# A change to a kernel

A Trainium2 kernel in Tile for eight cores. Each change is traced through the code before it is run; then its result is given, and at the end why.

## The inputs

From the reference program:

~~~python
kernel_name = 'mk_hybrid_d1_jaxref_r8_8fa225'
~~~

The reference program's inputs, by name, type and shape, before any split over the cores:

~~~text
L0_attn_a_hidden_states: bfloat16 [4, 512, 128]
L0_attn_a_ln1_g: bfloat16 [128]
L0_attn_a_ln1_b: bfloat16 [128]
L0_attn_a_wq: bfloat16 [128, 128]
L0_attn_a_bq: bfloat16 [128]
L0_attn_a_wk: bfloat16 [128, 128]
L0_attn_a_bk: bfloat16 [128]
L0_attn_a_wv: bfloat16 [128, 128]
L0_attn_a_bv: bfloat16 [128]
L0_attn_a_wproj: bfloat16 [128, 128]
L0_attn_a_bproj: bfloat16 [128]
L0_attn_a_ln2_g: bfloat16 [128]
L0_attn_a_ln2_b: bfloat16 [128]
L0_attn_a_w1: bfloat16 [128, 512]
L0_attn_a_b1: bfloat16 [512]
L0_attn_a_w2: bfloat16 [512, 128]
L0_attn_a_b2: bfloat16 [128]
L0_attn_b_Wq: bfloat16 [128, 128]
L0_attn_b_bq: bfloat16 [128]
L0_attn_b_Wk: bfloat16 [128, 128]
L0_attn_b_bk: bfloat16 [128]
L0_attn_b_Wv: bfloat16 [128, 128]
L0_attn_b_bv: bfloat16 [128]
L0_attn_b_Wo: bfloat16 [128, 128]
L0_attn_b_bo: bfloat16 [128]
L0_ffn_W1: bfloat16 [8, 512, 128]
L0_ffn_W2: bfloat16 [8, 128, 512]
L0_ffn_Wr: bfloat16 [8, 128]
~~~

## The kernel

This version passes the check below. Lines that stand in the diff are not repeated here, as marked.

~~~python
import numpy as np
import ml_dtypes
import concourse.bass as bass
import concourse.tile as tile
from concourse import mybir
BF = mybir.dt.bfloat16
F32 = mybir.dt.float32
AF = mybir.ActivationFunctionType
OP = mybir.AluOpType
AX = mybir.AxisListType
ET = mybir.EngineType
EPS = 1e-5
NK = 320
NQ = 288
def input_shard_spec():
    return {"L0_attn_a_hidden_states": (("core_a", "core_b"), None, None)}
def _bf(a):
    return np.asarray(a, np.float32).astype(ml_dtypes.bfloat16)
def _constants():
    p = np.arange(128)
    ident = np.eye(128, dtype=np.float32)
    mask4 = ((p[None, None, :] // 8) % 4 == np.arange(4)[None, :, None]) * np.ones((128, 1, 1))
    neg = -(p[:, None] % 32 == np.arange(32)[None, :]).astype(np.float32)
    blk = (p[:, None] // 32 == p[None, :] // 32).astype(np.float32)
    mones = (np.arange(32)[None, :] // 8 == p[:, None] // 32).astype(np.float32)
    real = (p[:, None] % 32 >= 16).astype(np.float32)
    mask_k = ((p[:, None] // 8) % 4 == np.arange(4)[None, :]).astype(np.float32)
# ... lines 28 to 34 stand in the diff
    pm = np.concatenate(
# ... lines 36 to 41 stand in the diff
        for g in list(gens):
            try:
                next(g)
            except StopIteration:
                gens.remove(g)
def kernel(tc, ins, outs):
    nc = tc.nc
    out = outs[0]
    A = lambda n: ins["L0_attn_a_" + n]
    B = lambda n: ins["L0_attn_b_" + n]
    FF = lambda n: ins["L0_ffn_" + n]
    pack, f32s, pm_np = _constants()
    pack_d = nc.inline_tensor(pack, name="pack_consts")
    f32_d = nc.inline_tensor(f32s, name="f32_consts")
    pm_d = nc.inline_tensor(pm_np, name="pm_consts")
    x = A("hidden_states")[0]
    PE, ACT, DVE, POOL = nc.tensor, nc.scalar, nc.vector, nc.gpsimd
    sc = float(8.0**-0.5)
    with (
# ... lines 61 to 67 stand in the diff
    ):
        bank = lambda i: pp.tile([128, 512], F32, name="b%d" % i)
        mm = lambda o, l, r, s=False, e=False, **k: PE.matmul(
            o, l, r, start=s, stop=e, skip_group_check=True, **k
        )
        bc = lambda v, n=128: v.broadcast_to([128, n])
        def load(eng, src, shape, nm, dt=BF):
            t = wp.tile(shape, dt, name=nm)
            eng.dma_start(out=t[:], in_=src)
            return t
        def col(eng, src, nm):
            t = wp.tile([128, 1], BF, name=nm)
            with nc.allow_non_contiguous_dma(reason="bias column"):
# ... lines 81 to 151 stand in the diff
        DVE.tensor_scalar(wkg[:], wk[:], ln1g[:], None, OP.mult)
        DVE.tensor_scalar(wqg[:], wq[:], ln1g[:], None, OP.mult)
# ... lines 154 to 165 stand in the diff
        mm(xtp[:, 128:256], xh[:, 1, :], P0)
# ... lines 167 to 206 stand in the diff
                for h in range(4):
                    mm(
# ... lines 209 to 353 stand in the diff
            m_ = rp.tile([128, 2], F32, name="mv2")
            DVE.bn_aggr(out=m_[:], in_=st[:])
            DVE.tensor_scalar(m_[:, 1:2], m_[:, 1:2], EPS, None, OP.add)
            yield
            r_ = rp.tile([128, 1], F32, name="rstd")
            POOL.tensor_tensor(r_[:], m_[:, 1:2], nhalf[:], OP.pow)
            yield
            h_ = rp.tile([128, 128], BF, name="xhat")
            DVE.tensor_scalar(h_[:], src, m_[:, 0:1], r_[:], OP.subtract, OP.mult)
            yield
            mm(tp, h_[:], ident, s=True, e=True)
            yield
            DVE.tensor_copy(dst, tp)
            if extra is not None:
                ACT.activation(extra[0], extra[1], AF.Copy)
# ... lines 369 to 390 stand in the diff
            for c in range(4):
                mm(R[a][:, 0:128], gT[:, a, 128 * c : 128 * c + 128], w2[:, c, :], e=(c == 3))
# ... lines 393 to 403 stand in the diff
            mm(lgp, src, wrT[:], s=True, e=True)
            m8 = rp.tile([128, 8], F32, name="m8")
            th = rp.tile([128, 4], F32, name="th")
            t2 = rp.tile([128, 8], F32, name="t2")
            gg = rp.tile([128, 8], F32, name="gg")
            DVE.max(out=m8[:], in_=lgp)
            DVE.tensor_tensor(th[:, 0:1], m8[:, 0:1], m8[:, 1:2], OP.subtract)
            ACT.activation(th[:, 1:2], th[:, 0:1], AF.Tanh, scale=0.5)
            DVE.tensor_scalar(th[:, 2:3], th[:, 1:2], -0.5, 0.5, OP.mult, OP.add)
            DVE.tensor_scalar(gg[:], lgp, m8[:, 1:2], th[:, 2:3], OP.is_ge, OP.mult)
# ... lines 414 to 420 stand in the diff
                if k < len(seq):
                    a, e = seq[k]
                    z = bank(ZB[k % 3])
                    for c in range(4):
                        o = 512 * e + 128 * c
                        mm(z[:, 128 * c : 128 * c + 128], W1T[:, 0, o : o + 128], xTs(a), s=True, e=True)
                    h = hp.tile([128, 512], BF, name="h")
                    ACT.activation(h[:], z[:], AF.Silu)
                    hs[k] = h
                if k >= 2:
                    a, e = seq[k - 2]
                    y = bank(YB[k % 3])
                    for c in range(4):
                        mm(
                            y[:, 0:128], hs[k - 2][:, 128 * c : 128 * c + 128], W2T[:, c, 128 * e : 128 * e + 128],
                            s=(c == 0), e=(c == 3),
                        )
                    dst = outs_(a) if e == 7 else Xs(a)
# ... lines 439 to 467 stand in the diff
        def split(a):
            POOL.tensor_copy(hl[a][:, 0, :], X[:, a, :])
            POOL.tensor_tensor(hl[a][:, 1, :], X[:, a, :], hl[a][:, 0, :], OP.subtract)
        with tc.collective(
            replica_groups=[list(range(8))], shared_outs=[halo[:], every[0][:], every[1][:]], sems=3
        ) as cc:
            tq = {1: bank(3)}
            ch1 = ln_T(
                X[:, 1, :], tq[1][:, 0:128], x2T[:, 128:256], "b", extra=(hsend[:], tq[1][:, 64:128])
            )
            nx = lambda: next(ch1, None)
            def send_halo():
# ... lines 480 to 487 stand in the diff
            tT = ap.tile([128, 2, 128], BF, name="tT")
            VO = ap.tile([128, 4, 128], BF, name="VO")
            PT = ap.tile([128, 2, 256], BF, name="PT")
            X4 = ap.tile([128, 2, 128], F32, name="X4")
            x3T = ap.tile([128, 2, 128], BF, name="x3T")
            spb = {1: bank(5), 0: bank(6)}
            vob = bank(7)
# ... lines 495 to 501 stand in the diff
            mm(spb[1][:, 64:256], tT[:, 1, :], x2T[:, 128:320], s=True)
            tq0 = bank(4)
            for _ in ln_T(X[:, 0, :], tq0[:, 0:128], x2T[:, 0:128], "b"):
                pass
            split(0)
            mm(spb[1][:, 0:64], tT[:, 1, :], x2T[:, 64:128], e=True)
            t_proj(0, tb1[:, 128:256])
            mm(spb[0][:, 0:192], tT[:, 0, :], x2T[:, 0:192], s=True, e=True)
            mm(vob[:, 256:384], x2T[:, 64:192], Mvo)
            mm(vob[:, 0:128], x2T[:, 0:128], Mvo)
# ... lines 512 to 533 stand in the diff
                x3 = x3b[a][:, 0:128]
                mm(x3, bc(Bo[:]), ident, s=True)
                mm(x3, bc(Bv[:]), Wo[:])
                mm(x3, perm, hl[a][:, 0, :])
# ... lines 538 to 547 stand in the diff
                mm(pb[:, 0:128], Pw[a][:, 1, 0:128], perm)
                mm(pb[:, 128:256], Pw[a][:, 1, 128:256], perm, e=(nw == 2))
                if nw == 3:
                    mm(pb[:, 128:256], Pw[a][:, 2, 128:256], perm, e=True)
# ... lines 552 to 580 stand in the diff
~~~

## The check

Each version is built for the chip and then run in the instruction-level simulator with its race detector on. The run must end, and the outputs must be finite and agree with the reference within bounds. A version can fail by a data race, a semaphore race, a deadlock, NaN or inf, wrong values, a read of memory that it has not written, or a refusal by the build. The simulator fills memory that was never written with NaN and refuses most reads of bytes that still belong to an earlier tile. Tile gives a tile its slot at its first write; tiles of one tag take their slots in the order in which the code first writes them, while other ready work may be reordered; a deadlock over slots is found when the kernel is built.

## Change 1, to the kernel above

~~~diff
--- before.py
+++ after.py
@@ -28,7 +28,11 @@
     pack = np.concatenate([ident, mask4.reshape(128, 512), neg, mones, mones * real, blk], axis=1)
     tau = np.arange(NQ) - 16
     alpha = np.where(tau < 16, 1.0, ((tau - 16) % 32) / 31.0).reshape(9, 32)
-    aw = np.stack([1.0 - alpha, alpha], axis=1).reshape(1, -1)
+    aw = np.zeros((1, 512), np.float32)
+    for b in range(9):
+        qs = {0: slice(16, 32), 8: slice(0, 16)}.get(b, slice(0, 32))
+        for w in range(2):
+            aw[0, ucol(b, w) : ucol(b, w) + uw(b)] = alpha[b, qs] if w else 1.0 - alpha[b, qs]
     f32s = np.concatenate([mask_k, real, np.broadcast_to(aw, (128, aw.shape[1]))], axis=1).astype(np.float32)
     rev = ident[::-1]
     zero = np.zeros((128, 128), np.float32)
@@ -36,6 +40,23 @@
         [np.concatenate([ident, zero, ident], 1), np.concatenate([zero, rev, rev], 1)], axis=0
     )
     return _bf(pack), f32s, _bf(pm)
+def uw(b):
+    return 16 if b in (0, 8) else 32
+def ucol(b, w):
+    return 16 * w if b == 0 else 32 + 64 * (b - 1) + 32 * w if b < 8 else 480 + 16 * w
+ROUNDS = (((0, 1, 2, 3, 8), ((0, 224), (480, 512))), ((4, 5, 6, 7), ((224, 480),)))
+def dcol(r, u):
+    return u - 224 if r else u if u <= 224 else u - 256
+def pieces(r):
+    o, res = 0, []
+    for lo, hi in ROUNDS[r][1]:
+        for c in range(10):
+            u0 = max(lo, ucol(c - 1, 1) if c else 0)
+            u1 = min(hi, ucol(c + 1, 0) + uw(c + 1) if c < 8 else 512)
+            if u0 < u1:
+                res.append((c, u0, u1, o))
+                o += u1 - u0
+    return res, o
 def interleave(*gens):
     gens = list(gens)
     while gens:
@@ -61,7 +82,7 @@
         tc.sbuf_pool(name="w", bufs=1) as wp,
         tc.sbuf_pool(name="act", bufs=1) as ap,
         tc.sbuf_pool(name="rot", bufs=4) as rp,
-        tc.sbuf_pool(name="ex", bufs=4) as ep,
+        tc.sbuf_pool(name="ex", bufs=8) as ep,
         tc.sbuf_pool(name="hid", bufs=4) as hp,
         tc.psum_pool(name="ps", bufs=1) as pp,
         tc.manual_schedule(engines={ET.PE, ET.Activation, ET.DVE, ET.Pool, ET.SP}),
@@ -81,71 +102,76 @@
                 eng.dma_start(out=t[:], in_=src.rearrange("(n p) -> p n", p=128))
             return t
         SP = nc.sync
+        zero = wp.tile([128, 512], BF, name="zero")
+        DVE.memset(zero[:], 0.0)
         xr = ap.tile([128, 4, 128], BF, name="xr")
         xv = x.rearrange("(a p) d -> p a d", p=128)
         SP.dma_start(out=xr[:, 0:2, :], in_=xv[:, 0:2, :])
-        ACT.dma_start(out=xr[:, 2:4, :], in_=xv[:, 2:4, :])
+        SP.dma_start(out=xr[:, 2:4, :], in_=xv[:, 2:4, :])
+        ACT.preload_act_table_set("natural_log_exp_and_others")
+        wk = load(ACT, A("wk")[:, :], [128, 128], "wk")
+        wq = load(ACT, A("wq")[:, :], [128, 128], "wq")
         pk = load(ACT, pack_d[:, :], [128, pack.shape[1]], "pk")
+        ln1g = col(POOL, A("ln1_g"), "ln1g")
+        ln1b = col(POOL, A("ln1_b"), "ln1b")
+        bq = col(POOL, A("bq"), "bq")
         half = SP.partition_id() % 2
         pm = wp.tile([128, 384], BF, name="pm")
         SP.dma_start(out=pm[:], in_=pm_d[bass.ds(half * 128, 128), :])
         P0, P1, perm = pm[:, 0:128], pm[:, 128:256], pm[:, 256:384]
-        wk = load(ACT, A("wk")[:, :], [128, 128], "wk")
-        ln1g = col(ACT, A("ln1_g"), "ln1g")
-        wq = load(ACT, A("wq")[:, :], [128, 128], "wq")
-        ln1b = col(ACT, A("ln1_b"), "ln1b")
-        bq = col(ACT, A("bq"), "bq")
+        wv = load(SP, A("wv")[:, :], [128, 128], "wv")
         mk = load(SP, f32_d[:, 0:5], [128, 5], "mk", F32)
-        wv = load(SP, A("wv")[:, :], [128, 128], "wv")
         bv = col(SP, A("bv"), "bv")
         wproj = load(SP, A("wproj")[:, :], [128, 128], "wproj")
+        aw = load(SP, f32_d[:, 5 : 5 + 512], [128, 512], "aw", F32)
         bproj = col(SP, A("bproj"), "bproj")
         b2 = col(SP, A("b2"), "b2")
+        w1 = load(SP, A("w1")[:, :], [128, 512], "w1")
+        ln2g = col(SP, A("ln2_g"), "ln2g")
         ln2b = col(SP, A("ln2_b"), "ln2b")
-        w1 = load(SP, A("w1")[:, :], [128, 512], "w1")
         b1 = load(SP, A("b1").rearrange("(o f) -> o f", o=1), [1, 512], "b1")
-        ln2g = col(SP, A("ln2_g"), "ln2g")
-        aw = load(SP, f32_d[:, 5 : 5 + 576], [128, 576], "aw", F32)
+        Wq, Wk, Wv, Wo = (load(SP, B(n)[:, :], [128, 128], "B" + n) for n in ("Wq", "Wk", "Wv", "Wo"))
+        Bq = col(SP, B("bq"), "Bbq")
         wr = load(SP, FF("Wr")[:, :], [8, 128], "wr")
         w2 = load(SP, A("w2")[:, :].rearrange("(c p) d -> p c d", p=128), [128, 4, 128], "w2")
-        Wq, Wk, Wv, Wo = (load(SP, B(n)[:, :], [128, 128], "B" + n) for n in ("Wq", "Wk", "Wv", "Wo"))
-        Bq, Bv, Bo = (col(SP, B(n), "B" + n) for n in ("bq", "bv", "bo"))
         W1T = wp.tile([128, 1, 4096], BF, name="W1T")
         W2T = wp.tile([128, 4, 1024], BF, name="W2T")
         SP.dma_start_transpose(out=W1T[:], in_=FF("W1").rearrange("e f d -> (e f) d"))
         SP.dma_start_transpose(out=W2T[:], in_=FF("W2").rearrange("e d f -> (e d) f"))
+        Bv, Bo = (col(SP, B(n), "B" + n) for n in ("bv", "bo"))
         ident = pk[:, 0:128]
         mask4 = pk[:, 128:640].rearrange("p (h k) -> p h k", h=4)
         negI = pk[:, 640:672]
         mones, mones0 = pk[:, 672:704], pk[:, 704:736]
         blk = pk[:, 736:864]
-        ACT.preload_act_table_set("natural_log_exp_and_others")
         pidv = DVE.partition_id()
         partner = (pidv // 2) * 2 + (1 - pidv % 2)
         def const(nm, shape, v, dt=F32):
             t = wp.tile(shape, dt, name=nm)
             POOL.memset(t[:], v)
             return t
+        eps2 = const("eps2", [128, 1], EPS * EPS)
         epst = const("epst", [128, 1], EPS)
-        eps2 = const("eps2", [128, 1], EPS * EPS)
         nhalf = const("nhalf", [128, 1], -0.5)
         ones1 = const("ones1", [1, 128], 1.0, BF)
-        Pw = [const("Pw%d" % a, [128, 3, 256], 0.0, BF) for a in range(2)]
-        cnt = const("cnt", [128, 2, 3], 0.0)
-        POOL.memset(cnt[0:64, 0, 0:1], 1.0)
-        POOL.memset(cnt[64:128, 0, 0:2], 0.5)
-        POOL.memset(cnt[0:64, 1, 0:2], 0.5)
-        POOL.memset(cnt[64:128, 1, 1:3], 0.5)
+        def filler(t, n, w=512):
+            for _ in range(n):
+                mm(t[:, 512 - w : 512], zero[:, 0:128], zero[:, 0:w], s=True, e=True)
+        fill0 = bank(7)
+        filler(fill0, 11)
         mv = ap.tile([128, 4, 2], F32, name="mv")
-        for a in range(4):
-            st = rp.tile([128, 6], F32, name="st")
-            DVE.bn_stats(out=st[:], in_=xr[:, a, :])
-            DVE.bn_aggr(out=mv[:, a, :], in_=st[:])
+        sts = [rp.tile([128, 6], F32, name="st") for _ in range(4)]
+        for a in range(5):
+            if a < 4:
+                DVE.bn_stats(out=sts[a][:], in_=xr[:, a, :])
+            if a > 0:
+                DVE.bn_aggr(out=mv[:, a - 1, :], in_=sts[a - 1][:])
         lg = ap.tile([128, 2, 4], F32, name="lgx")
         rs = ap.tile([128, 2, 4], F32, name="rsx")
         ACT.activation(lg[:, 1, :], mv[:, :, 1], AF.Ln, bias=eps2[:], scale=1.0 + EPS)
+        ACT.activation(rs[:, 1, :], lg[:, 1, :], AF.Exp, scale=-0.5)
         ACT.activation(lg[:, 0, :], mv[:, :, 1], AF.Ln, bias=epst[:])
-        ACT.activation(rs[:], lg[:], AF.Exp, scale=-0.5)
+        ACT.activation(rs[:, 0, :], lg[:, 0, :], AF.Exp, scale=-0.5)
         wkg = ap.tile([128, 128], BF, name="wkg")
         wqg = ap.tile([128, 128], BF, name="wqg")
         wk4 = ap.tile([128, 4, 128], BF, name="wk4")
@@ -154,12 +180,16 @@
         xh = ap.tile([128, 4, 128], BF, name="xh")
         for a in (0, 3, 1, 2):
             DVE.tensor_scalar(xh[:, a, :], xr[:, a, :], mv[:, a, 0:1], rs[:, 1, a : a + 1], OP.subtract, OP.mult)
-        DVE.tensor_tensor(wk4[:], wkg.unsqueeze(1).broadcast_to([128, 4, 128]), mask4, OP.mult)
+        wvg = ap.tile([128, 128], BF, name="wvg")
+        wv4 = ap.tile([128, 4, 128], BF, name="wv4")
+        POOL.tensor_scalar(wvg[:], wv[:], ln1g[:], None, OP.mult)
+        POOL.tensor_tensor(wv4[:], wvg.unsqueeze(1).broadcast_to([128, 4, 128]), mask4, OP.mult)
         xn = ap.tile([128, 4, 128], BF, name="xn")
-        for a in range(4):
+        for a in (0, 3):
             POOL.tensor_scalar(xn[:, a, :], xr[:, a, :], mv[:, a, 0:1], rs[:, 0, a : a + 1], OP.subtract, OP.mult)
         sm = bank(7)
         mm(sm[:, 0:1], wq[:], ln1b[:], s=True, e=True)
+        mm(sm[:, 1:2], wv[:], ln1b[:], s=True, e=True)
         xtp = bank(6)
         mm(xtp[:, 0:128], xh[:, 0, :], P0, s=True)
         mm(xtp[:, 0:128], xh[:, 3, :], P1)
@@ -167,40 +197,46 @@
         mm(xtp[:, 256:304], xh[:, 1, :], P1[:, 0:48])
         mm(xtp[:, 128:256], xh[:, 2, :], P1)
         mm(xtp[:, 256:304], xh[:, 2, :], P0[:, 0:48], e=True)
+        xT = ap.tile([128, NK], BF, name="xT")
+        DVE.tensor_copy(xT[:, 16:176], xtp[:, 0:160])
+        ACT.activation(xT[:, 176:NK], xtp[:, 160:304], AF.Copy)
+        ACT.activation(xT[:, 0:16], xtp[:, 0:16], AF.Copy)
         bqf = ap.tile([128, 1], F32, name="bqf")
         DVE.tensor_tensor(bqf[:], sm[:, 0:1], bq[:], OP.add)
-        xT = ap.tile([128, NK], BF, name="xT")
-        DVE.tensor_copy(xT[:, 16:NK], xtp[:, 0:304])
-        ACT.activation(xT[:, 0:16], xtp[:, 0:16], AF.Copy)
         qp, kp = bank(0), bank(1)
         mm(qp[:, 0:NQ], wqg[:], xT[:, 0:NQ], s=True, e=True)
         mm(kp[:, 0:NK], wkg[:], xT[:], s=True, e=True)
-        qd = ap.tile([128, 9, 2, 32], BF, name="qd")
+        qT = ap.tile([128, 9, 32], BF, name="qT")
+        qd = ap.tile([128, 512], BF, name="qd")
         kT = ap.tile([128, NK], BF, name="kT")
         qv = qp[:, 0:NQ].rearrange("p (b q) -> p b q", q=32)
-        DVE.tensor_scalar(qd[:, :, 0, :], qv, bqf[:], None, OP.add)
+        DVE.tensor_scalar(qT[:], qv, bqf[:], None, OP.add)
         ACT.activation(kT[:], kp[:, 0:NK], AF.Copy)
         Q4 = ap.tile([128, 9, 4, 32], BF, name="Q4")
-        for h in range(4):
-            DVE.tensor_scalar(Q4[:, :, h, :], qd[:, :, 0, :], mk[:, h : h + 1], None, OP.mult)
+        for h in range(3):
+            DVE.tensor_scalar(Q4[:, :, h, :], qT[:], mk[:, h : h + 1], None, OP.mult)
+        ACT.activation(Q4[:, :, 3, :], qT[:], AF.Copy, scale=mk[:, 3:4])
         K4 = ap.tile([128, 10, 4, 32], BF, name="K4")
         V4 = ap.tile([128, 10, 128], BF, name="V4")
         K4f = K4.rearrange("p c h k -> p (c h k)")
         V4f = V4.rearrange("p c k -> p (c k)")
+        bvf = ap.tile([128, 1], BF, name="bvf")
+        DVE.tensor_tensor(bvf[:], sm[:, 1:2], bv[:], OP.add)
+        DVE.tensor_tensor(wk4[:], wkg.unsqueeze(1).broadcast_to([128, 4, 128]), mask4, OP.mult)
         k4b = [bank(2), bank(3), bank(4)]
         for i in range(3):
             n = 4 if i < 2 else 2
             kv = k4b[i].rearrange("p (c h k) -> p c h k", c=4, h=4)
             for h in range(4):
                 mm(kv[:, 0:n, h, :], wk4[:, h, :], xT[:, 128 * i : 128 * i + 32 * n], s=(h == 0), e=(h == 3))
+        qd_ = lambda lo, hi: qd[:, lo:hi].rearrange("p (b w q) -> p b w q", w=2, b=1 if hi - lo == 32 else 7)
+        dup = lambda v: v.unsqueeze(2).broadcast_to([128, v.shape[1], 2, v.shape[2]])
         ACT.activation(K4f[:, 0:512], k4b[0][:], AF.Copy)
-        ACT.activation(qd[:, :, 1, :], qd[:, :, 0, :], AF.Copy)
+        POOL.tensor_copy(qd_(0, 32), dup(qT[:, 0:1, 16:32]))
+        ACT.activation(qd_(32, 480), dup(qT[:, 1:8, :]), AF.Copy)
+        POOL.tensor_copy(qd_(480, 512), dup(qT[:, 8:9, 0:16]))
         ACT.activation(K4f[:, 512:1024], k4b[1][:], AF.Copy)
         ACT.activation(K4f[:, 1024:1280], k4b[2][:, 0:256], AF.Copy)
-        wvg = ap.tile([128, 128], BF, name="wvg")
-        wv4 = ap.tile([128, 4, 128], BF, name="wv4")
-        POOL.tensor_scalar(wvg[:], wv[:], ln1g[:], None, OP.mult)
-        POOL.tensor_tensor(wv4[:], wvg.unsqueeze(1).broadcast_to([128, 4, 128]), mask4, OP.mult)
         def v4_mm(i, vb):
             for k in range(4 if i < 2 else 2):
                 c = 4 * i + k
@@ -209,145 +245,166 @@
                         vb[32 * h : 32 * h + 32, 128 * k : 128 * k + 128], xT[:, 32 * c : 32 * c + 32], wv4[:, h, :],
                         s=True, e=True, tile_position=(0, 32 * h),
                     )
-        rounds = ((0, 4), (4, 4), (8, 1))
-        steps = [(r, g) for r in range(3) for g in range(4)]
+        steps = [(r, g) for r in range(2) for g in range(4)]
         ns = len(steps)
-        SR, S, E, D, ND = {}, {}, {}, {}, {}
+        SR, S, E, D, ND, BM = {}, {}, {}, {}, {}, {}
         cw = ap.tile([128, 2, NQ], BF, name="cw")
-        def span(r, j):
-            b0, nb = rounds[r]
-            u0, u1 = max(0, 2 * j - 1), min(2 * nb, 2 * j + 3)
-            off = sum(min(2 * nb, 2 * i + 3) - max(0, 2 * i - 1) for i in range(-1, j))
-            return b0 + j, 32 * u0, 32 * u1, 32 * off
-        def keys(r):
-            b0, nb = rounds[r]
-            return [j for j in range(-1, nb + 1) if b0 + j >= 0]
         def do_sr(i):
             r, g = steps[i]
-            b0, nb = rounds[r]
             t = SR[i] = bank(i % 2)
             gs = slice(32 * g, 32 * g + 32)
-            for k in range(nb):
-                b = b0 + k
+            bs = ROUNDS[r][0]
+            for k, b in enumerate(bs):
                 q = Q4[gs, b].rearrange("p h q -> p (h q)")
                 lo = 96 * k
                 if b == 0:
                     mm(t[:, lo : lo + 32], q, kT[gs, 0:32], s=True)
                     mm(t[:, lo + 32 : lo + 96], q, kT[gs, 0:64])
                 else:
-                    mm(t[:, lo : lo + 96], q, kT[gs, 32 * (b - 1) : 32 * (b + 2)], s=(k == 0), e=(k == nb - 1))
+                    mm(t[:, lo : lo + 96], q, kT[gs, 32 * (b - 1) : 32 * (b + 2)], s=(k == 0), e=(k == len(bs) - 1))
+                yield
         def do_s(i):
             r, g = steps[i]
-            b0, nb = rounds[r]
             t = S[i] = bank(2 + g)
             gs = slice(32 * g, 32 * g + 32)
-            qf = qd.rearrange("p b w q -> p (b w q)")
-            for n, j in enumerate(keys(r)):
-                c, u0, u1, o = span(r, j)
+            for n, (c, u0, u1, o) in enumerate(pieces(r)[0]):
                 mm(
-                    t[:, o : o + u1 - u0], K4[gs, c].rearrange("p h k -> p (h k)"),
-                    qf[gs, 64 * b0 + u0 : 64 * b0 + u1], s=(n == 0),
+                    t[:, o : o + u1 - u0], K4[gs, c].rearrange("p h k -> p (h k)"), qd[gs, u0:u1], s=(n == 0),
                 )
+                yield
         def do_max(i):
-            r, g = steps[i]
-            b0, nb = rounds[r]
-            bm = rp.tile([128, 4, 3], F32, name="bm")
+            nb = len(ROUNDS[steps[i][0]][0])
+            bm = BM[i] = rp.tile([128, 5, 3], F32, name="bm")
             DVE.reduce_max(
                 out=bm.rearrange("p b k -> p (b k)")[:, 0 : 3 * nb],
                 in_=SR[i][:, 0 : 96 * nb].rearrange("p (b k) -> p b k", k=32), axis=AX.X,
             )
-            m = rp.tile([128, 4, 2], BF, name="m")
+        def do_diag(i):
+            r, g = steps[i]
+            nb = len(ROUNDS[r][0])
+            bm = BM[i]
+            m = rp.tile([128, 5, 2], BF, name="m")
             DVE.tensor_tensor(m[:, 0:nb, :], bm[:, 0:nb, 0:2], bm[:, 0:nb, 1:3], OP.max)
-            d = D[i] = rp.tile([128, 8, 32], BF, name="D")
-            POOL.tensor_tensor(
-                d[:, 0 : 2 * nb, :],
-                m.rearrange("p b w -> p (b w)")[:, 0 : 2 * nb].unsqueeze(2).broadcast_to([128, 2 * nb, 32]),
-                negI.unsqueeze(1).broadcast_to([128, 2 * nb, 32]), OP.mult,
-            )
+            d = D[i] = rp.tile([128, 256], BF, name="D")
+            def diag(eng, lo, hi, b0, b1, q0, q1):
+                n, q = 2 * (b1 - b0), q1 - q0
+                eng.tensor_tensor(
+                    d[:, lo:hi].rearrange("p (u q) -> p u q", q=q),
+                    m.rearrange("p b w -> p (b w)")[:, 2 * b0 : 2 * b1].unsqueeze(2).broadcast_to([128, n, q]),
+                    negI[:, q0:q1].unsqueeze(1).broadcast_to([128, n, q]), OP.mult,
+                )
+            if r == 0:
+                diag(POOL, 0, 32, 0, 1, 16, 32)
+                diag(DVE, 32, 224, 1, 4, 0, 32)
+                diag(POOL, 224, 256, 4, 5, 0, 16)
+            else:
+                diag(POOL if g % 2 else DVE, 0, 256, 0, 4, 0, 32)
         def do_sub_exp(i):
             r, g = steps[i]
-            b0, nb = rounds[r]
-            df = D[i].rearrange("p u q -> p (u q)")
-            for j in keys(r):
-                c, u0, u1, o = span(r, j)
-                mm(S[i][:, o : o + u1 - u0], blk, df[:, u0:u1], e=(j == nb))
-            lo = 32 if b0 == 0 else 0
+            ps, tot = pieces(r)
+            for c, u0, u1, o in ps:
+                mm(S[i][:, o : o + u1 - u0], blk, D[i][:, dcol(r, u0) : dcol(r, u0) + u1 - u0], e=(o + u1 - u0 == tot))
             e = E[i] = ep.tile([128, 512], BF, name="E")
-            ACT.activation(e[:, lo : 128 * nb], S[i][:, lo : 128 * nb], AF.Exp, scale=sc)
-        def do_pv(i):
-            r, g = steps[i]
-            b0, nb = rounds[r]
-            if g == 0:
-                ND[r] = bank((6, 7, 0)[r])
-            t, w = ND[r], 64 * nb
-            ps = slice(32 * g, 32 * g + 32)
-            for n, j in enumerate(keys(r)):
-                c, u0, u1, o = span(r, j)
-                rhs = E[i][:, o : o + u1 - u0]
-                mm(t[ps, u0:u1], V4[:, c, ps], rhs, s=(n == 0), tile_position=(0, 32 * g))
-                mm(t[ps, w + u0 : w + u1], mones0 if c == 0 else mones, rhs, e=(j == nb), tile_position=(0, 32 * g))
+            ACT.activation(e[:, 0:tot], S[i][:, 0:tot], AF.Exp, scale=sc)
+        def do_pv(r):
+            t = ND[r] = bank(6 + r)
+            ps, tot = pieces(r)
+            for n, (c, u0, u1, o) in enumerate(ps):
+                d0 = dcol(r, u0)
+                for den in range(2):
+                    for g in range(4):
+                        hs = slice(32 * g, 32 * g + 32)
+                        lhs = V4[:, c, hs] if not den else mones0 if c == 0 else mones
+                        mm(
+                            t[hs, 256 * den + d0 : 256 * den + d0 + u1 - u0], lhs, E[4 * r + g][:, o : o + u1 - u0],
+                            s=(n == 0 and not den), e=(n == len(ps) - 1 and den == 1), tile_position=(0, 32 * g),
+                        )
         def do_norm(r):
-            b0, nb = rounds[r]
-            w = 64 * nb
             t = ND[r]
             l = rp.tile([128, 256], F32, name="lnd")
             ri = rp.tile([128, 256], F32, name="rden")
             na = rp.tile([128, 256], F32, name="na")
-            ACT.activation(l[:, 0:w], t[:, w : 2 * w], AF.Ln)
-            ACT.activation(ri[:, 0:w], l[:, 0:w], AF.Exp, scale=-1.0)
-            DVE.tensor_tensor(na[:, 0:w], t[:, 0:w], aw[:, 64 * b0 : 64 * b0 + w], OP.mult)
-            o = cw.rearrange("p w (b q) -> p b w q", q=32)
-            f = lambda z: z[:, 0:w].rearrange("p (b w q) -> p b w q", w=2, q=32)
-            DVE.tensor_tensor(o[:, b0 : b0 + nb], f(na), f(ri), OP.mult)
-        do_sr(0)
-        do_sr(1)
-        vb = [bank(5), bank(6), bank(7)]
-        v4_mm(0, vb[0])
-        v4_mm(1, vb[1])
-        v4_mm(2, vb[2])
-        do_s(0)
-        for i in range(ns):
-            do_max(i)
-            if i + 2 < ns:
-                do_sr(i + 2)
+            ACT.activation(l[:], t[:, 256:512], AF.Ln)
+            ACT.activation(ri[:], l[:], AF.Exp, scale=-1.0)
+            yield
+            for lo, hi in ROUNDS[r][1]:
+                d0 = dcol(r, lo)
+                DVE.tensor_tensor(na[:, d0 : d0 + hi - lo], t[:, d0 : d0 + hi - lo], aw[:, lo:hi], OP.mult)
+            parts = ((1, 4, 32, 224, 32), (0, 1, 0, 32, 16), (8, 9, 224, 256, 16)) if r == 0 else ((4, 8, 0, 256, 32),)
+            for b0, b1, lo, hi, q in parts:
+                l0 = 32 * b0 + (16 if b0 == 0 else 0)
+                o = cw[:, :, l0 : l0 + q * (b1 - b0)].rearrange("p w (b q) -> p b w q", q=q)
+                f = lambda z: z[:, lo:hi].rearrange("p (b w q) -> p b w q", w=2, q=q)
+                (POOL if b0 in (0, 8) else DVE).tensor_tensor(o, f(na), f(ri), OP.mult)
+            yield
+        run = lambda *g: interleave(*g)
+        v4b = [bank(5), bank(6), bank(7)]
+        run(do_sr(0), do_sr(1))
+        run(do_s(0))
+        v4_mm(0, v4b[0])
+        v4_mm(1, v4b[1])
+        v4_mm(2, v4b[2])
+        R = {}
+        def residual(a):
+            R[a] = bank(a)
+            r = R[a][:, 0:128]
+            mm(r, P0, xr[:, a, :], s=True)
+            mm(r, P1, xr[:, 3 - a, :])
+            mm(r, P0, xn[:, a, :])
+            mm(r, P1, xn[:, 3 - a, :])
+            mm(r, bc(bproj[:]), ident)
+            mm(r, bc(b2[:]), ident)
+            mm(r, bc(bvf[:]), wproj[:])
+        for i in range(ns + 2):
+            if i < ns:
+                do_max(i)
+                run(
+                    *([do_sr(i + 2)] if i + 2 < ns else []),
+                    *([do_s(i + 1)] if i + 1 < ns else []),
+                )
             if i == 0:
-                ACT.activation(V4f[:, 0:128], vb[0][:, 0:128], AF.Copy, scale=mk[:, 4:5])
-                ACT.activation(V4f[:, 128:512], vb[0][:, 128:512], AF.Copy)
-                ACT.activation(V4f[:, 512:1024], vb[1][:], AF.Copy)
-                ACT.activation(V4f[:, 1024:1280], vb[2][:, 0:256], AF.Copy)
-                sm = bank(7)
-                mm(sm[:, 0:1], wv[:], ln1b[:], s=True, e=True)
-                bvf = ap.tile([128, 1], BF, name="bvf")
-                bpb = ap.tile([128, 1], F32, name="bpb")
-            if i + 1 < ns:
-                do_s(i + 1)
-            do_sub_exp(i)
-            if i == 2:
-                DVE.tensor_tensor(bvf[:], sm[:, 0:1], bv[:], OP.add)
-                DVE.tensor_tensor(bpb[:], bproj[:], b2[:], OP.add)
+                ACT.activation(V4f[:, 0:128], v4b[0][:, 0:128], AF.Copy, scale=mk[:, 4:5])
+                ACT.activation(V4f[:, 128:512], v4b[0][:, 128:512], AF.Copy)
+                ACT.activation(V4f[:, 512:1024], v4b[1][:], AF.Copy)
+                ACT.activation(V4f[:, 1024:1280], v4b[2][:, 0:256], AF.Copy)
+            if 1 <= i <= ns:
+                do_diag(i - 1)
             if i == 3:
-                mm(sm[:, 1:2], wproj[:], bvf[:], s=True, e=True)
-                cb = ap.tile([128, 1], BF, name="cb")
-            if i == 4:
-                DVE.tensor_tensor(cb[:], sm[:, 1:2], bpb[:], OP.add)
+                for a in (1, 2):
+                    POOL.tensor_scalar(
+                        xn[:, a, :], xr[:, a, :], mv[:, a, 0:1], rs[:, 0, a : a + 1], OP.subtract, OP.mult
+                    )
             if i >= 2:
-                do_pv(i - 2)
-            if i == 7:
-                do_norm(0)
-        do_pv(ns - 2)
-        do_norm(1)
-        do_pv(ns - 1)
-        do_norm(2)
-        R = [bank(1), bank(2)]
-        for a in range(2):
-            mm(R[a][:, 0:128], P0, xr[:, a, :], s=True)
-            mm(R[a][:, 0:128], P1, xr[:, 3 - a, :])
-            mm(R[a][:, 0:128], P0, xn[:, a, :])
-            mm(R[a][:, 0:128], P1, xn[:, 3 - a, :])
-            mm(R[a][:, 0:128], bc(cb[:]), ident)
+                do_sub_exp(i - 2)
+            if i == 6:
+                do_pv(0)
+                nm0 = do_norm(0)
+            if i in (7, 8):
+                next(nm0)
+        for a in (1, 0):
+            residual(a)
+        do_pv(1)
+        run(do_norm(1))
+        ACT.preload_act_table_set("gelu_and_others")
         for a in (1, 0):
             for w in range(2):
                 mm(R[a][:, 0:128], cw[:, w, 16 + 128 * a : 144 + 128 * a], wproj[:], e=(w == 1))
+        f0, f1 = bank(3), bank(4)
+        wT = ap.tile([128, 3, 128], BF, name="wT")
+        for i, w in enumerate((Wq, Wk, Wv)):
+            mm(f0[:, 128 * i : 128 * i + 128], w[:], ident, s=True, e=True)
+        ACT.activation(wT.rearrange("p i d -> p (i d)"), f0[:, 0:384], AF.Copy)
+        mm(f1[:, 0:8], wr[:], ident[0:8, 0:8], s=True, e=True)
+        mm(f1[:, 128:256], wT[:, 0, :], wT[:, 1, :], s=True, e=True)
+        mm(f1[:, 256:384], wT[:, 2, :], Wo[:], s=True, e=True)
+        mm(f1[:, 384:385], wT[:, 1, :], Bq[:], s=True, e=True)
+        mq = ap.tile([128, 256], BF, name="mq")
+        tb = ap.tile([128, 1], F32, name="tb")
+        wrT = ap.tile([128, 8], BF, name="wrT")
+        ACT.activation(wrT[:], f1[:, 0:8], AF.Copy)
+        ACT.activation(mq[:], f1[:, 128:384], AF.Copy)
+        ACT.activation(tb[:], f1[:, 384:385], AF.Copy, scale=-sc)
+        Mqk, Mvo = mq[:, 0:128], mq[:, 128:256]
         def ln_T(src, tp, dst, nm, extra=None):
             st = rp.tile([128, 6], F32, name="st")
             DVE.bn_stats(out=st[:], in_=src)
@@ -369,22 +426,29 @@
             yield
         w1g = ap.tile([128, 512], BF, name="w1g")
         POOL.tensor_scalar(w1g[:], w1[:], ln2g[:], None, OP.mult)
-        brow = bank(0)
-        mm(brow[0:1, :], ln2b[:], w1[:], s=True, e=True)
-        b1r = ap.tile([1, 512], BF, name="b1r")
-        DVE.tensor_tensor(b1r[:], brow[0:1, :], b1[:], OP.add)
+        Pw = [const("Pw%d" % a, [128, 3, 256], 0.0, BF) for a in range(2)]
+        cnt = const("cnt", [128, 2, 3], 0.0)
+        POOL.memset(cnt[0:64, 0, 0:1], 1.0)
+        POOL.memset(cnt[64:128, 0, 0:2], 0.5)
+        POOL.memset(cnt[0:64, 1, 0:2], 0.5)
+        POOL.memset(cnt[64:128, 1, 1:3], 0.5)
         hT = ap.tile([128, 2, 128], BF, name="hT")
         gT = ap.tile([128, 2, 512], BF, name="gT")
         X = ap.tile([128, 2, 128], F32, name="X")
         x1T = ap.tile([128, 2, 128], BF, name="x1T")
         tpb = [bank(3), bank(4)]
         fb = [bank(5), bank(6)]
-        ZB, YB = (5, 6, 7), (0, 1, 2)
+        fl = bank(7)
+        ZB = (5, 6, 7)
+        def ffn_bias(a):
+            for c in range(4):
+                o = fb[a][:, 128 * c : 128 * c + 128]
+                mm(o, b1[:, 128 * c : 128 * c + 128], ones1[:], s=(c == 0))
+                mm(o, w1[:, 128 * c : 128 * c + 128], bc(ln2b[:]))
         def ffn(a):
             yield from ln_T(R[a][:, 0:128], tpb[a][:, 0:128], hT[:, a, :], "f")
             for c in range(4):
                 o = fb[a][:, 128 * c : 128 * c + 128]
-                mm(o, b1r[:, 128 * c : 128 * c + 128], ones1[:], s=(c == 0))
                 mm(o, w1g[:, 128 * c : 128 * c + 128], hT[:, a, :], e=(c == 3))
             ACT.activation(gT[:, a, :], fb[a][:], AF.Gelu)
             yield
@@ -393,11 +457,12 @@
             yield
             ACT.activation(X[:, a, :], R[a][:, 0:128], AF.Copy)
             yield from ln_T(R[a][:, 0:128], tpb[a][:, 0:128], x1T[:, a, :], "m")
+        ffn_bias(1)
+        ffn_bias(0)
+        filler(fl, 2)
         interleave(ffn(1), ffn(0))
-        lt = bank(7)
-        mm(lt[:, 0:8], wr[:], ident[0:8, 0:8], s=True, e=True)
-        wrT = ap.tile([128, 8], BF, name="wrT")
-        DVE.tensor_copy(wrT[:], lt[:, 0:8])
+        ACT.preload_act_table_set("silu_and_others")
+        filler(fl, 4)
         G = {}
         def gates(a, src, bk):
             lgp = bk[:, 0:8]
@@ -414,7 +479,7 @@
             DVE.tensor_scalar(t2[:], lgp, m8[:, 0:1], th[:, 1:2], OP.is_ge, OP.mult)
             DVE.tensor_tensor(gg[:], gg[:], t2[:], OP.add)
             G[a] = gg
-        def experts(order, xTs, Xs, outs_, hooks):
+        def experts(order, xTs, Xs, outs_, hooks, YB):
             seq = [(a, e) for a in order for e in range(8)]
             hs = {}
             for k in range(len(seq) + 2):
@@ -439,29 +504,12 @@
                     DVE.scalar_tensor_tensor(dst, y[:, 0:128], G[a][:, e : e + 1], Xs(a), OP.mult, OP.add)
                 for fn in hooks.get(k, ()):
                     fn()
-        def fold_b():
-            f0, f1 = bank(3), bank(4)
-            wT = ap.tile([128, 3, 128], BF, name="wT")
-            for i, w in enumerate((Wq, Wk, Wv)):
-                mm(f0[:, 128 * i : 128 * i + 128], w[:], ident, s=True, e=True)
-            DVE.tensor_copy(wT.rearrange("p i d -> p (i d)"), f0[:, 0:384])
-            mm(f1[:, 0:128], wT[:, 0, :], wT[:, 1, :], s=True, e=True)
-            mm(f1[:, 128:256], wT[:, 2, :], Wo[:], s=True, e=True)
-            mm(f1[:, 256:257], wT[:, 1, :], Bq[:], s=True, e=True)
-            mq = ap.tile([128, 256], BF, name="mq")
-            tb = ap.tile([128, 1], F32, name="tb")
-            DVE.tensor_copy(mq[:], f1[:, 0:256])
-            DVE.tensor_copy(tb[:], f1[:, 256:257])
-            return mq[:, 0:128], mq[:, 128:256], tb
-        Mqk, Mvo, tb = fold_b()
         x2T = ap.tile([128, 320], BF, name="x2T")
         hsend = ap.tile([128, 64], BF, name="hsend")
         halo = ap.tile([128, 8, 64], BF, name="halo")
         every = [ap.tile([128, 8, 128], BF, name="every%d" % a) for a in range(2)]
         O = ap.tile([128, 2, 128], BF, name="O")
         tpa = {1: bank(3), 0: bank(4)}
-        for a in (1, 0):
-            gates(a, x1T[:, a, :], tpa[a])
         hl = {}
         for a in range(2):
             hl[a] = ap.tile([128, 2, 128], BF, name="hl%d" % a)
@@ -480,8 +528,11 @@
                 cc.remote_dma_broadcast_einops(halo[:], hsend[:], remote_sem=cc.sems[0], repeat="R p f -> S p R f")
             experts(
                 (1, 0), lambda a: x1T[:, a, :], lambda a: X[:, a, :], lambda a: X[:, a, :],
-                {9: [nx], 10: [nx, nx], 11: [nx], 12: [nx, send_halo, lambda: split(1)]},
+                {1: [lambda: gates(1, x1T[:, 1, :], tpa[1])], 5: [lambda: gates(0, x1T[:, 0, :], tpa[0])],
+                 9: [nx], 10: [nx, nx], 11: [nx], 12: [nx, send_halo, lambda: split(1)]},
+                (0, 1, 2),
             )
+            ACT.preload_act_table_set("exp_and_others")
             cc.wait_inc(cc.sems[0], 16, acquire=[halo[:]])
             DVE.tensor_copy(x2T[:, 256:320], halo.rearrange("p r f -> p (r f)")[:, bass.ds(partner * 64, 64)])
             W0 = {0: 0, 1: 64}
@@ -495,7 +546,7 @@
             vkeys = ((0, 0), (0, 128), (1, 64), (1, 192))
             def t_proj(a, b):
                 mm(b, Mqk, x2T[:, 128 * a : 128 * a + 128], s=True, e=True)
-                ACT.activation(tT[:, a, :], b, AF.Identity, bias=tb[:])
+                ACT.activation(tT[:, a, :], b, AF.Identity, bias=tb[:], scale=-sc)
             tb1 = bank(3)
             t_proj(1, tb1[:, 0:128])
             mm(vob[:, 384:512], x2T[:, 192:320], Mvo, s=True)
@@ -512,22 +563,23 @@
             mm(vob[:, 128:256], x2T[:, 128:256], Mvo, e=True)
             ptb = {1: bank(0), 0: bank(1)}
             x3b = {1: bank(2), 0: bank(3)}
+            tpc = {}
             def attn(a):
                 nw = 3 if a else 2
                 width = 64 * (nw + 1)
                 bm = rp.tile([128, 4], F32, name="bmb")
-                DVE.reduce_max(
-                    out=bm[:, 0 : nw + 1], in_=spb[a][:, 0:width].rearrange("p (b k) -> p b k", k=64), axis=AX.X
+                DVE.tensor_reduce(
+                    out=bm[:, 0 : nw + 1], in_=spb[a][:, 0:width].rearrange("p (b k) -> p b k", k=64),
+                    axis=AX.X, op=OP.min,
                 )
                 nm = rp.tile([128, 3], F32, name="nmb")
-                DVE.tensor_tensor(nm[:, 0:nw], bm[:, 0:nw], bm[:, 1 : nw + 1], OP.max)
-                DVE.tensor_scalar(nm[:, 0:nw], nm[:, 0:nw], -sc, None, OP.mult)
+                DVE.tensor_tensor(nm[:, 0:nw], bm[:, 0:nw], bm[:, 1 : nw + 1], OP.min)
                 yield
                 su = rp.tile([128, 3], F32, name="sub")
                 for w in range(nw):
                     ks = slice(64 * w, 64 * w + 128)
                     ACT.activation(
-                        Pw[a][:, w, ks], spb[a][:, ks], AF.Exp, bias=nm[:, w : w + 1], scale=sc,
+                        Pw[a][:, w, ks], spb[a][:, ks], AF.Exp, bias=nm[:, w : w + 1], scale=-1.0,
                         accum_out=su[:, w : w + 1],
                     )
                 yield
@@ -538,10 +590,9 @@
                 mm(x3, perm, hl[a][:, 1, :])
                 yield
                 DVE.reciprocal(su[:, 0:nw], su[:, 0:nw])
-                DVE.tensor_tensor(su[:, 0:nw], su[:, 0:nw], cnt[:, a, 0:nw], OP.mult)
                 for w in range(nw):
                     ks = slice(64 * w, 64 * w + 128)
-                    DVE.tensor_scalar(Pw[a][:, w, ks], Pw[a][:, w, ks], su[:, w : w + 1], None, OP.mult)
+                    DVE.tensor_scalar(Pw[a][:, w, ks], Pw[a][:, w, ks], su[:, w : w + 1], cnt[:, a, w : w + 1], OP.mult, OP.mult)
                 yield
                 pb = ptb[a]
                 mm(pb[:, 0:128], Pw[a][:, 0, 0:128], perm, s=True)
@@ -552,29 +603,33 @@
                 if a == 1:
                     ACT.activation(VO.rearrange("p c d -> p (c d)"), vob[:], AF.Copy)
                 yield
-                ACT.activation(PT[:, a, :], pb[:, 0:256], AF.Copy)
+                DVE.tensor_copy(PT[:, a, 0:128], pb[:, 0:128])
+                ACT.activation(PT[:, a, 128:256], pb[:, 128:256], AF.Copy)
                 yield
                 mm(x3, PT[:, a, 0:128], VO[:, 2 * a, :])
                 mm(x3, PT[:, a, 128:256], VO[:, 2 * a + 1, :], e=True)
                 yield
                 ACT.activation(X4[:, a, :], x3, AF.Copy)
-                tb_ = bank(4) if a else bank(2)
-                yield from ln_T(x3, tb_[:, 0:128], x3T[:, a, :], "c")
-                gates(a, x3T[:, a, :], tb_[:, 128:256])
+                tb_ = x3b[a]
+                yield from ln_T(x3, tb_[:, 256:384], x3T[:, a, :], "c")
+                tpc[a] = tb_
             interleave(attn(1), attn(0))
+            ACT.preload_act_table_set("silu_and_others")
             def send(a):
                 cc.remote_dma_broadcast_einops(
                     every[a][:], O[:, a, :], remote_sem=cc.sems[1 + a], repeat="R p f -> S p R f"
                 )
-            ov = out.rearrange("b (h a p) d -> p b h a d", h=2, a=2)
+            ov = out.rearrange("b (t p) d -> p b t d", t=4)
             def store(a):
                 cc.wait_inc(cc.sems[1 + a], 16, acquire=[every[a][:]])
                 ev = every[a].rearrange("p (b h) d -> p b h d", h=2)
                 for h in range(2):
-                    SP.dma_start(out=ov[:, :, h, a if h == 0 else 1 - a, :], in_=ev[:, :, h, :])
+                    (SP, ACT)[h].dma_start(out=ov[:, :, (0, 3)[h] if a == 0 else 1 + h, :], in_=ev[:, :, h, :])
             experts(
                 (1, 0), lambda a: x3T[:, a, :], lambda a: X4[:, a, :], lambda a: O[:, a, :],
-                {9: [lambda: send(1)], 17: [lambda: send(0)]},
+                {1: [lambda: gates(1, x3T[:, 1, :], tpc[1][:, 128:256])],
+                 5: [lambda: gates(0, x3T[:, 0, :], tpc[0][:, 128:256])], 9: [lambda: send(1)], 17: [lambda: send(0)]},
+                (0, 1, 4),
             )
             store(1)
             store(0)
~~~

### Trace

1. Hunks in order.
 - `aw` becomes 512 columns laid out by `ucol`/`uw`. `ROUNDS`, `dcol` and `pieces` are new, and `ex` goes to 8 slots.
 - Loads move between queues. New are `zero`, `filler` on bank 7, split `lg`/`rs`, and earlier `wvg`/`wv4`.
 - `xT` copies are split. `qT` and a 512-column `qd` replace the old `qd`. `bvf` comes from `sm[:, 1:2]`.
 - Attention A goes from three rounds to two: SR banks 0/1, S banks 2–5, ND banks 6/7.
 - `residual` uses banks 0/1. `fold_b` and `wrT` move into banks 3/4.
 - `ffn_bias` replaces `b1r`. `gates` become hooks. `YB` becomes an argument.
 - Attention B carries the sign in `tT`. `x3b` also holds the transpose and logits. Output stores use SP and ACT.

2. Does `pieces` cover each query unit by the right key chunks? Window w of block b needs chunks b-1+w and b+w, so chunk c serves (c-1,1), (c,0), (c,1), (c+1,0); the formula spans exactly these.
 Round 0: c0 0–64 at 0; c1 16–128 at 64; c2 64–192 at 176; c3 128–224 at 304; c4 192–224 at 400; then c7 480–496 at 432; c8 480–512 at 448; c9 496–512 at 480; total 496.
 Round 1: c3 224–256, c4 224–320, c5 256–384, c6 320–448, c7 384–480, c8 448–480; total 512. Both fit one bank and the `E` tile. Round 0 is 16 short of 512 because unit (0,0) has no chunk -1.

3. Do D, aw and cw follow that layout? `dcol(0,480)=224` and `dcol(1,224)=0`. Round 0 diag writes 0–32 from index 0 with q 16–32, 32–224 from indices 1–3, and 224–256 from index 4 (block 8) with q 0–16. Together they fill 256 columns. The `parts` put block 0 at `cw` 16–32, blocks 1–3 at 32–128, 4–7 at 128–256, 8 at 256–272. The projection reads 16–272 exactly, so the dropped `cw` columns are never read. `aw` uses the same `ucol`, and the load `5 : 5 + 512` matches the packed width.

4. Could a start flag in `do_pv` erase another sum? `s=(n == 0 and not den)` fires once per g, each in its own quadrant `t[hs, ...]`. By the Trainium skill's PSUM page the clear covers bank × quadrant, and a later write without start overwrites where the bit is clear. c0 writes 0–64; c1 adds on 16–64 and overwrites 64–128. The denominators at 256+ are overwritten first, then added. Ln reads 256–512, all written, including columns 224–256 from c7–c9.

5. Are slots cyclic anywhere in the loop? At i=0: `do_max(0)`, then `do_sr(2)` into bank 0 and `do_s(1)` into bank 3. `v4b` is evacuated at i=0. At i=2, `do_s(3)` takes bank 5 after `v4b[0]` was read. At i=3, `do_s(4)` takes bank 2; S[0] was consumed by `do_sub_exp(0)` at i=2. At i=6, `do_pv(0)` uses E[0..3], finished by i=5, and bank 6 after `v4b[1]`. At i=9, `do_sub_exp(7)` makes the eighth E, which fits `bufs=8`. `BM` and `D` live one iteration each within four slots. `next(nm0)` at 7 and 8 meets two yields, so no StopIteration.

6. After the loop: R[1] in bank 1 follows `do_max(7)`, R[0] in bank 0 follows `do_max(6)`. ND[1] in bank 7 follows `v4b[2]`. `f0`/`f1` in banks 3/4 follow S[5], S[6]. `fb` in 5/6 follows S[7] and ND[0]; `fl` in 7 follows ND[1]. Every earlier holder's last reader is written before the next first write.

7. Early bank 7: `fill0` is only PE-written, then `sm`. The second `sm` start clears bits, not column 0's data. `bqf` and `bvf` read `sm` before `v4_mm(2)`. `zero` is memset before the fillers.

8. `xT`: 16–176 from DVE, 176–320 and 0–16 from ACT, so all 320 are written. DVE and ACT share `xtp`'s bank; would that collide? The engines' accesses are to one tile, and dependency tracking for same-bank pairs serialises them. The same closes the split `PT` copy.

9. `qd` operands: `qd_(0,32)` is [128,1,2,16] and the `dup` source the same; the middle is [128,7,2,32]. POOL touches only SBUF there, and in `diag` and the `cw` writes. `xn` 1 and 2 are written at i=3, before `residual`.

10. Bias algebra: `bc(bproj)` and `bc(b2)` against `ident` give the row bias, and `bc(bvf)` with `wproj` gives the projected one, matching the removed `cb`. `ffn_bias` puts b1 through K=1 `ones1` and w1ᵀ·ln2b through a broadcast moving operand; one start per bank, later columns overwrite first, then `w1g` adds. This equals `b1r`.

11. Sign change: `tT` = -sc·(projection) plus `tb`, itself scaled by -sc. Scores are negated and scaled, `min` gives the negated maximum, and `scale=-1.0` with that bias gives exp(s − max). `cnt` moves into a second pointer scalar; both are F32, so they share one dtype, as the Trainium skill's Vector engine page requires.

12. Hooks: `gates(1)` runs at the end of k=1, and G[1] is first used at k=2. `gates(0)` runs at k=5, and G[0] is used from k=10. `tpa[1]` in bank 3 is written at k=1; `tq[1]` not before k=9. `gg` has four tiles in four slots.

13. Does putting the transpose and logits in `x3b` destroy x3? The `tp` start clears bits only, after x3's group ended; `h_` and X4 read data, which stays. Columns 256–384 and 128–136 are disjoint from 0–128. Second-half experts use 5–7 and (0,1,4), leaving banks 2/3 alone. Bank 4's prior tile `tq0` is finished.

14. Stores: old index 2h + (a or 1-a) gives 0, 3 for a=0 and 1, 2 for a=1; the new indices match. The ACT store follows `cc.wait_inc(..., acquire=[every[a][:]])`, which the tile tracking orders for readers of `every`. Which engine carries that wait is not printed.

15. The table preloads name sets; the Trainium skill lists `gelu_and_others` and `exp_and_others` but not `silu_and_others`, a small residual risk, along with Tanh under that set, where the compiler loads what an activation needs.

16. Forecast: no fault survives. The riskiest new access is the reuse of `x3b` for the transpose and logits; `tb_[:, 256:384]` and `tpc[a][:, 128:256]` keep the columns apart, and `(0, 1, 4)` keeps the bank free. A pass is expected.

Verdict before the run: it passes the check (chance of passing: 83 in 100).

### Result

The version passed the check.

## Why change 1 passed

A near version deadlocked:

~~~text
concourse.bass_interp.DeadlockException: Deadlock detected!
Tile b7_295 (needed by I-351, InstMatmult from kernel.py::91) is waiting for a slot of tag 'b7' (without tag= or offset=, a tile's tag is its name) of pool 'ps' (bufs=1); all of that tag's slots are held by b7_238.
If the tiles on a line above must be live at the same time, raise bufs= for their tag or give some of them another tag.
Core 0, ins I-352, InstMatmult from kernel.py::91 deadlocked waiting for instruction I-351, InstMatmult from kernel.py::91 to start in instruction I-352
[cut]
~~~

From that version to this one (the hunks that bear on the fault; 5 others are left out):

~~~diff
--- before.py
+++ after.py
@@ -221,4 +221,6 @@
         K4f = K4.rearrange("p c h k -> p (c h k)")
         V4f = V4.rearrange("p c k -> p (c k)")
+        bvf = ap.tile([128, 1], BF, name="bvf")
+        DVE.tensor_tensor(bvf[:], sm[:, 1:2], bv[:], OP.add)
         DVE.tensor_tensor(wk4[:], wkg.unsqueeze(1).broadcast_to([128, 4, 128]), mask4, OP.mult)
         k4b = [bank(2), bank(3), bank(4)]
@@ -354,5 +356,4 @@
             mm(r, bc(b2[:]), ident)
             mm(r, bc(bvf[:]), wproj[:])
-        bvf = ap.tile([128, 1], BF, name="bvf")
         for i in range(ns + 2):
             if i < ns:
@@ -370,5 +371,4 @@
                 do_diag(i - 1)
             if i == 3:
-                DVE.tensor_tensor(bvf[:], sm[:, 1:2], bv[:], OP.add)
                 for a in (1, 2):
                     POOL.tensor_scalar(
~~~

The easiest place to break was bank 7, one slot (`bufs=1`) taken first by `fill0`, then by `sm`, `v4b[2]`, `ND[1]` and later tiles. The rule, from the message and the code: a tile gets its slot only when the previous holder's last access is done, so that access must not depend on work queued behind the new tile's first write.

In the near version `bvf` read `sm[:, 1:2]` at `if i == 3`. `v4_mm(2, v4b[2])` stands before the loop, so on PE its first matmul into bank 7 had to wait for that DVE read. That read follows `do_max(2)` and `do_max(3)` on DVE, which need `do_sr(2)` and `do_sr(3)`. Both are written after `v4_mm(2)` on PE, and `manual_schedule` lists PE and DVE. The cycle closes: PE waits for DVE, DVE for PE.

The message says `b7_295` waits for tag `b7`, held by `b7_238`; the names are not mapped to variables, but in the lines shown `sm` is the only bank 7 tile with a read queued behind the next tile's first write, so these are `v4b[2]` and `sm`.

Here `DVE.tensor_tensor(bvf[:], sm[:, 1:2], bv[:], OP.add)` stands after the `sm` matmuls and before `k4b`, so `sm` is free before `v4_mm(2)`. The near version's deadlock was found while it was built, so no program was made and nothing reached a chip.

The trace in hindsight. The forecast was right. Step 7 decided it: "`bqf` and `bvf` read `sm` before `v4_mm(2)`" is exactly what the near version lacked, though the step did not spell out the cycle. One detail in step 1 is false: `fold_b` already used banks 3 and 4, so only `wrT` moved there, from bank 7; this changes nothing in the result. The piece counts (496 and 512), banks and hook indices recount as written. Step 14 left open which engine carries the wait: `cc.wait_inc` by default holds no engine, and later reads of `every[a]` wait for the count. Step 15 left `silu_and_others` open; the pass shows that the build accepts it, while the chip is not run.

To carry over. When a read of a PSUM tile moves into a later loop trip and that bank's next tile is first written before the loop, check whether the moved read depends on work queued behind that write.
